# A change to a kernel

A Trainium2 kernel in raw Bass. Each change is traced through the code before it is run; then its result is given, and at the end why.

## The inputs

From the reference program:

~~~python
kernel_name = 'mk_prb_d1_jaxref_r4_7d77a6'
~~~

The reference program's inputs, by name, type and shape:

~~~text
L0_attn_queries: float32 [4, 1024, 256]
L0_attn_Wq: float32 [256, 1024]
L0_attn_Wkv: float32 [256, 2048]
L0_attn_Wout: float32 [1024, 256]
L0_attn_bout: float32 [256]
L0_ffn_w_gate: float32 [704, 256]
L0_ffn_w_up: float32 [704, 256]
L0_ffn_w_down: float32 [256, 704]
~~~

## The kernel

This version passes the check below. Parts that the changes do not touch are left out, as marked.

~~~python
from contextlib import ExitStack
import numpy as np
import concourse.bass as bass
from concourse import mybir
F32 = mybir.dt.float32
F32R = mybir.dt.float32r
I32 = mybir.dt.int32
ALU = mybir.AluOpType
ACT = mybir.ActivationFunctionType
AX = mybir.AxisListType
P = 128
BATCH, SEQ, D = 4, 1024, 256
HEADS, DH, ROT = 16, 64, 32
INNER = HEADS * DH
FF = 704
BLOCK16 = 16
TOK = BATCH * SEQ
TILES = TOK // P
DC = D // P
FT = -(-FF // P)
FPAD = FT * P
FH = FF // 2
PAIRS = INNER // P
STEPS = BATCH * PAIRS
QT = SEQ // P
WP = 3 * P
GRP = 4
GCOL = GRP * P
SCALE = DH ** -0.5
EPS = 1e-5
EXPONENT = 0x7F800000
ROUND_AT = 1.5 * 2.0 ** 22
TIE_DOWN = 1.0 + 2.0 ** -21
HI, LO = 0, 1
PARTS = ((HI, HI), (LO, HI), (HI, LO))
class Chain:
    def __init__(self, eng, sem):
        self.eng, self.sem, self.base, self.n = eng, sem, 0, 0
    def turn(self, base):
        self.base, self.n = base, 0
# ... lines 41 to 43 left out
    def wait(self):
        self.eng.wait_ge(self.sem, self.base + self.n)
    def link(self, ins, beside=None):
# ... lines 47 to 50 left out
def blocks(ap):
    return ap.rearrange("p (n c) -> p n c", c=BLOCK16)
def spread(ap):
    return ap.unsqueeze(2).to_broadcast([P, ap.shape[1], BLOCK16])
# ... lines 55 to 83 left out
SCALE_OPS = 4
X_OPS = SCALE_OPS + 2
H_OPS = SCALE_OPS + 3
def weights_part(nc, sb, psum, sem, io, kept):
# ... lines 88 to 105 left out
    turned, high_out, low_out = sem("w_turned"), sem("w_high_out"), sem("w_low_out")
# ... lines 107 to 119 left out
    with nc.Block() as block:
        @block.sync
        def _(sp):
            full = FF // P
            for w, name in enumerate(("w_gate", "w_up")):
                rows = w_in[:, w, :].rearrange("p (t k) -> p t k", k=D)
                sp.dma_start(rows[:, 0:full, :],
                             io[name][0:full * P, :].rearrange("(t p) k -> p t k", p=P)).then_inc(w_ff_in[w], 16)
                sp.dma_start(rows[0:FF - full * P, full, :], io[name][full * P:FF, :]).then_inc(w_ff_in[w], 16)
            sp.dma_start(wd_in[:, :].rearrange("p (o k) -> p o k", o=DC)[:, :, 0:FF],
                         io["w_down"].rearrange("(o p) k -> p o k", p=P)).then_inc(w_ff_in[2], 16)
            sp.dma_start(ident[:, :], io["tables"][:, 0:P]).then_inc(tables_in, 16)
            sp.dma_start(x_all[:, :].rearrange("p (t d) -> p t d", d=D),
                         io["x"].rearrange("(t p) d -> p t d", p=P)).then_inc(x_in, 16)
            sp.dma_start(kept["bout"][:, :].rearrange("p (t d) -> p t d", d=D)[:, 0, :],
                         io["bout"].partition_broadcast(P)).then_inc(tables_in, 16)
            sp.dma_start(kept["rope"][:, :], io["tables"][:, P:]).then_inc(tables_in, 16)
            sp.dma_start(wo_in[:, :].rearrange("p (c n) -> p c n", c=PAIRS),
                         io["Wout"].rearrange("(c p) n -> p c n", p=P)).then_inc(wo_loaded, 16)
            for pr in range(PAIRS):
                u = pr % 2
                if pr >= 2:
                    sp.wait_ge(wp_low, pr - 1)
                sp.dma_start(wp_in[:, u, :], io["w_pairs"][pr]).then_inc(wp_loaded[u], 16)
                if pr >= 1:
                    sp.wait_ge(wp_low, pr)
                    sp.dma_start(io["wp_scratch"][pr - 1], wp_hl[:, 1 - u, :, :].bitcast(F32)).then_inc(wp_stored[1 - u], 16)
            sp.wait_ge(wp_low, PAIRS)
            sp.dma_start(io["wp_scratch"][PAIRS - 1], wp_hl[:, 1, :, :].bitcast(F32)).then_inc(wp_stored[1], 16)
            for u in range(2):
                sp.wait_ge(wp_stored[u], 16 * PAIRS // 2)
            sp.wait_ge(tables_in, 48)
        @block.gpsimd
        def _(pool):
            used, full = FF % P, FF // P
            nc.gpsimd.memset(w_in[used:P, :, full * D:FT * D], 0.0).then_inc(pads, 1)
            pool.wait_ge(pads, 1)
            nc.gpsimd.memset(wd_in[:, :].rearrange("p (o k) -> p o k", o=DC)[:, :, FF:FPAD], 0.0).then_inc(pads, 1)
            for pr in range(PAIRS):
                u = pr % 2
                pool.wait_ge(wp_high, pr + 1)
                nc.gpsimd.tensor_tensor(wp_hl[:, u, LO, :], wp_in[:, u, :], wp_hl[:, u, HI, :].bitcast(F32),
                                        ALU.subtract).then_inc(wp_low, 1)
            pool.wait_ge(wo_high, 1)
            nc.gpsimd.tensor_tensor(wo[:, LO, :], wo_in[:, :], wo[:, HI, :].bitcast(F32), ALU.subtract)
        @block.vector
        def _(dve):
            chain = Chain(dve, chain_s)
            def low_parts(n):
                dve.wait_ge(high_out, n + 1)
                for src, dst in outputs(n, *units[n]):
                    last = nc.vector.tensor_tensor(dst[LO], src, dst[HI].bitcast(F32), ALU.subtract)
                last.then_inc(low_out, 1)
            def statistics(k):
                if k == 0:
                    dve.wait_ge(x_in, 16)
                for t in range(GRP * k, GRP * (k + 1)):
                    nc.vector.bn_stats(stats[:, t, :], x_all[:, t * D:(t + 1) * D]).then_inc(stats_done, 1)
            dve.wait_ge(pads, 2)
            beside = [lambda k=k: statistics(k) for k in range(TILES // GRP)]
            for w in range(2):
                dve.wait_ge(w_ff_in[w], 32)
                block_scales(nc, chain, w_in[:, w, :], tmp)
                round_blocks(nc, chain, w_in[:, w, :], wq8[:, w, :], tmp).then_inc(quantised, 1)
                if w == 1:
                    low_parts(0)
                    low_parts(1)
            dve.wait_ge(w_ff_in[2], 16)
            block_scales(nc, chain, wd_in[:, :], tmp, beside[0:4])
            low_parts(2)
            low_parts(3)
            round_blocks(nc, chain, wd_in[:, :], wd8[:, :], tmp, beside[4:8]).then_inc(quantised, 1)
            dve.wait_ge(tables_in, 48)
            for t in range(1, GRP):
                nc.vector.tensor_copy(kept["bout"][:, t * D:(t + 1) * D], kept["bout"][:, 0:D])
            dve.wait_ge(stats_done, TILES)
            v = nc.vector
            even, odd = stats[:, :, 1], stats[:, :, 4]
            total, diff, spread, var, root = (a[:, :] for a in ln)
            chain.link(v.tensor_tensor(total, even, odd, ALU.add))
            chain.link(v.tensor_scalar(mean[:, :], total, 0.5, None, ALU.mult))
            chain.link(v.tensor_tensor(diff, even, odd, ALU.subtract))
            chain.link(v.tensor_tensor(spread, stats[:, :, 2], stats[:, :, 5], ALU.add))
            chain.link(v.scalar_tensor_tensor(out=diff, in0=diff, scalar=0.25, in1=diff, op0=ALU.mult, op1=ALU.mult))
            chain.link(v.scalar_tensor_tensor(out=var, in0=spread, scalar=1.0 / D, in1=diff, op0=ALU.mult, op1=ALU.add))
            v.tensor_scalar(var, var, EPS, None, ALU.add).then_inc(var_ready, 1)
            dve.wait_ge(sd_ready, 1)
            chain.link(v.reciprocal(root, root))
            chain.link(v.tensor_tensor(total, root, root, ALU.mult))
            chain.link(v.scalar_tensor_tensor(out=total, in0=total, scalar=-0.5, in1=var, op0=ALU.mult, op1=ALU.mult))
            chain.link(v.scalar_tensor_tensor(out=rstd[:, :], in0=total, scalar=1.5, in1=root, op0=ALU.add, op1=ALU.mult))
            for n in range(4, len(units)):
                low_parts(n)
        @block.scalar
        def _(act):
            def high_parts(n):
                act.wait_ge(turned, n + 1)
                for src, dst in outputs(n, *units[n]):
                    last = nc.scalar.activation(dst[HI], src, ACT.Copy)
                last.then_inc(high_out, 1)
            def high_pair(pr):
                u = pr % 2
                act.wait_ge(wp_loaded[u], 16 * (pr // 2 + 1))
                if pr >= 2:
                    act.wait_ge(wp_stored[u], 16 * (pr // 2))
                nc.scalar.activation(wp_hl[:, u, HI, :], wp_in[:, u, :], ACT.Copy).then_inc(wp_high, 1)
            for pairs, tiles in (((0, 1), (0, 1)), ((2, 3), (2, 3)), ((4, 5, 6, 7), ())):
                for pr in pairs:
                    high_pair(pr)
                for n in tiles:
                    high_parts(n)
            act.wait_ge(wo_loaded, 16)
            nc.scalar.activation(wo[:, HI, :], wo_in[:, :], ACT.Copy).then_inc(wo_high, 1)
            for n in range(4, len(units)):
                high_parts(n)
            act.wait_ge(var_ready, 1)
            nc.scalar.activation(ln[4][:, :], ln[3][:, :], ACT.Sqrt).then_inc(sd_ready, 1)
        @block.tensor
        def _(pe):
            pe.wait_ge(tables_in, 48)
            for n, (kind, w, c) in enumerate(units):
                pe.wait_ge(quantised, w + 1 if kind == "gu" else 3)
                if n >= 2:
                    pe.wait_ge(low_out, n - 1)
                dst = ps[n % 2]
                if kind == "gu":
                    for t in range(FT):
                        last = nc.tensor.transpose(dst[:, t * P:(t + 1) * P],
                                                   wq8[:, w, t * D + c * P:t * D + (c + 1) * P], ident[:, :])
                else:
                    for j in range(c, min(c + 4, FT)):
                        for o in range(DC):
                            at = (j - c) * D + o * P
                            last = nc.tensor.transpose(dst[:, at:at + P],
                                                       wd8[:, o * FPAD + j * P:o * FPAD + (j + 1) * P], ident[:, :])
                last.then_inc(turned, 1)
def ffn_part(nc, sb, psum, sem, io, kept):
    NG = TILES // GRP
# ... lines 258 to 297 left out
    def ahead(g, k):
        return type(g) is not int or g + k < NG
    def h_tmp(t):
        return tmp[0], scales[:, t % 2, :], *tmp[2:]
    def x_parts(t):
        for to, c0 in ((xnT, 0), (xqT, 2 * P)):
            yield to[:, t], x_ps[:, c0:c0 + 2 * P].rearrange("p (c n) -> p c n", c=DC)
    with nc.Block() as block:
        @block.vector
        def _(dve):
# ... lines 308 to 337 left out
            def low_h(n):
                dve.wait_ge(h_high, n + 1)
                nc.vector.tensor_tensor(hT[:, LO, :, :], turn[:, 0:FPAD].rearrange("p (c n) -> p c n", c=FT),
                                        hT[:, HI, :, :].bitcast(F32), ALU.subtract).then_inc(h_low, 1)
            def add_rest(g, u, t):
                dve.wait_ge(down_done, g * GRP + t + 1)
                dve.wait_ge(bias_added, g + 1)
                if not (type(g) is int and g * GRP + t < 2):
                    dve.wait_ge(res_stored[t % 2], 16 * (g * 2 + t // 2))
                nc.vector.tensor_tensor(res[:, t % 2, :], down_ps[:, 0:D], xb[:, u, t * D:(t + 1) * D],
                                        ALU.add).then_inc(res_ready, 1)
            def group(g, u):
                chain.turn(first_ops + g * GRP * H_OPS)
                for t in range(GRP):
                    n = g * GRP + t
                    early = type(n) is int and n < 2
                    later = []
                    if t == 0 and ahead(g, 2):
# ... lines 356 to 366 left out
                    if not early:
                        low_h(n - 2)
                    if not (type(n) is int and n == 0):
                        dve.wait_ge(hq_ready, n)
                    scaled, masked, bounded, summed, _, _ = round_steps(nc.vector, nc.vector, h[:, :], hq[:, 0:FF], h_tmp(t))
# ... lines 372 to 400 left out
        def _(pool):
            chain = Chain(pool, pool_chain)
            def x_steps_of(g, u):
                scaled, _, _, added, rounded, last = round_steps(nc.gpsimd, nc.vector, xn[:, u, :], xq[:, u, :], xtmp)
                def scale():
                    pool.wait_ge(x_steps, X_OPS * (g - 1) + SCALE_OPS)
                    scaled().then_inc(y_ready, 1)
                def add_and_subtract():
                    chain.turn((g - 1) * 2)
                    pool.wait_ge(x_steps, X_OPS * g)
                    chain.link(added())
                    chain.link(rounded())
                return scale, add_and_subtract, lambda: last().then_inc(group_ready, 1)
            def round_h(n, t):
                *_, rounded, last = round_steps(nc.gpsimd, nc.vector, h[:, :], hq[:, 0:FF], h_tmp(t))
                pool.wait_ge(h_summed, n + 1)
                rounded().then_inc(h_rounded, 1)
                if not (type(n) is int and n == 0):
                    pool.wait_ge(h_turned, n)
                pool.wait_ge(h_rounded, n + 1)
                last().then_inc(hq_ready, 1)
            def bias(g, u):
                nc.gpsimd.tensor_tensor(xb[:, u, :], x_all[:, bass.ds(g * GRP * D, GRP * D)], kept["bout"][:, :],
                                        ALU.add).then_inc(bias_added, 1)
            def group(g, u):
                x_work = x_steps_of(g + 2, u) if ahead(g, 2) else (None,) * 3
                for t in range(GRP):
                    if t == GRP - 1 and ahead(g, 1) and not (type(g) is int and g == 0):
                        pool.wait_ge(res_ready, g * GRP)
                    if t and x_work[t - 1]:
                        x_work[t - 1]()
                    if t == GRP - 1 and ahead(g, 1):
                        bias(g + 1, 1 - u)
                    round_h(g * GRP + t, t)
            for work in x_steps_of(1, 1):
                work()
            bias(0, 0)
            groups(pool, group)
        @block.scalar
        def _(act):
            def high_x(n, t):
                act.wait_ge(x_turned, n + 1)
                if t == 0 and not (type(n) is int and n == 0):
                    act.wait_ge(xn_stored, 4 * n)
                for to, src in x_parts(t):
                    ins = nc.scalar.activation(to[:, HI], src, ACT.Copy)
                ins.then_inc(x_high, 1)
            def high_h(n):
                act.wait_ge(h_turned, n + 1)
                if not (type(n) is int and n == 0):
                    act.wait_ge(down_done, n)
                nc.scalar.activation(hT[:, HI, :, :], turn[:, 0:FPAD].rearrange("p (c n) -> p c n", c=FT),
                                     ACT.Copy).then_inc(h_high, 1)
            def silu(n):
                act.wait_ge(gate_up, n + 1)
                if not (type(n) is int and n == 0):
                    act.wait_ge(h_done, n)
                nc.scalar.activation(sg[:, :].rearrange("p (a n) -> p a n", a=2), gate_ps[:, :, 0:FH],
                                     ACT.Silu).then_inc(silu_done, 1)
            def group(g, u):
                for t in range(GRP):
                    n = g * GRP + t
                    if t + 1 < GRP or ahead(g, 1):
                        silu(n + 1)
                    if ahead(g, 1):
                        high_x(n + GRP, t)
                    if not (type(n) is int and n == 0):
                        high_h(n - 1)
            for t in range(GRP):
                high_x(t, t)
            silu(0)
            groups(act, group)
            high_h(TILES - 1)
        @block.tensor
        def _(pe):
            def turn_x(n, u, t):
                if not (type(n) is int and n == 0):
                    pe.wait_ge(x_low, n)
                for i, src in enumerate((xn, xq)):
                    for c in range(DC):
                        ins = nc.tensor.transpose(x_ps[:, (DC * i + c) * P:(DC * i + c + 1) * P],
                                                  src[:, u, t * D + c * P:t * D + (c + 1) * P], ident[:, :])
                ins.then_inc(x_turned, 1)
            def gate_and_up(n, t):
                pe.wait_ge(x_low, n + 1)
                for w, ps in enumerate((gate_ps, up_ps)):
                    if not (type(n) is int and n == 0):
                        pe.wait_ge(h_done if w else silu_done, n)
                    for a in range(2):
                        k = 0
                        for xs, ws in PARTS:
                            for c in range(DC):
                                ins = nc.tensor.matmul(ps[:, a, 0:FH], xqT[:, t, xs, c, :],
                                                       wgT[:, ws, c, w, a * FH:(a + 1) * FH],
                                                       start=k == 0, stop=k == 3 * DC - 1)
                                k += 1
                ins.then_inc(gate_up, 1)
            def turn_h(n):
                pe.wait_ge(hq_ready, n + 1)
                for j in range(FT):
                    ins = nc.tensor.transpose(turn[:, j * P:(j + 1) * P], hq[:, j * P:(j + 1) * P], ident[:, :])
                ins.then_inc(h_turned, 1)
            def down(n):
                pe.wait_ge(h_low, n + 1)
                if not (type(n) is int and n == 0):
                    pe.wait_ge(res_ready, n)
                k = 0
                for hs, ws in PARTS:
                    for j in range(FT):
                        ins = nc.tensor.matmul(down_ps[:, 0:D], hT[:, hs, j, :], wdT[:, ws, j * D:(j + 1) * D],
                                               start=k == 0, stop=k == 3 * FT - 1)
                        k += 1
                ins.then_inc(down_done, 1)
            def group(g, u):
                for t in range(GRP):
# ... lines 516 to 518 left out
                    if ahead(g, 1):
                        if t == 0:
                            pe.wait_ge(group_ready, g + 1)
                        turn_x(n + GRP, 1 - u, t)
                    if not (type(n) is int and n < 2):
                        down(n - 2)
                    if not (type(n) is int and n == 0):
                        turn_h(n - 1)
            pe.wait_ge(pad_zero, 1)
# ... lines 528 to 536 left out
        def _(sp):
            def store_x(g):
                sp.wait_ge(x_low, (g + 1) * GRP)
                sp.dma_start(io["xn_scratch"][bass.ds(g * GRP, GRP)].rearrange("t p n -> p t n"),
                             xnT[:, :, :, :, :].rearrange("p t h c n -> p t (h c n)").bitcast(F32)).then_inc(xn_stored, 16)
            def group(g, more):
                for t in range(GRP):
                    n = g * GRP + t
                    if more and t == GRP - 2:
                        store_x(g + 1)
                    sp.wait_ge(res_ready, n + 1)
                    sp.dma_start(io["part_scratch"][bass.ds(n, 1)].rearrange("t p n -> p (t n)"),
                                 res[:, t % 2, :]).then_inc(res_stored[t % 2], 16)
            store_x(0)
            with sp.Fori(0, NG - 1) as g:
                group(g, True)
            group(NG - 1, False)
            sp.wait_ge(xn_stored, 16 * NG)
            for u in range(2):
                sp.wait_ge(res_stored[u], 16 * TILES // 2)
def attention_part(nc, sb, psum, sem, io, kept):
    ident, rope = kept["ident"], kept["rope"]
    xT = sb("xT", [P, QT, 2, DC, P], F32R)
    w = [sb(f"w{i}", [P, 2, DC, WP], F32R) for i in range(2)]
    q_hl = [sb(f"q_hl{i}", [P, 2, SEQ], F32R) for i in range(2)]
    k_hi = [sb(f"k_hi{i}", [P, 2, SEQ], F32R) for i in range(2)]
    k_lo = [sb(f"k_lo{i}", [P, 2, SEQ], F32R) for i in range(2)]
    v_hl = [sb(f"v_hl{i}", [P, QT, 2, 2, DH], F32R) for i in range(2)]
    prob = [sb(f"prob{i}", [P, SEQ], F32) for i in range(2)]
    pT = [sb(f"pT{i}", [P, 2, QT, GCOL], F32R) for i in range(2)]
    ab = sb("ab", [P, 2, 4, 2, ROT], F32)
    yrot = sb("yrot", [P, 2, 4, 2, DH], F32)
    neg_max = sb("neg_max", [P, 2], F32)
    sums = sb("sums", [P, 2 * GRP], F32)
    inv_sum = sb("inv_sum", [P, 2 * GRP], F32)
    lowsum = sb("lowsum", [DH, GCOL], F32)
    o_raw = sb("o_raw", [P, 2, GCOL], F32)
    inv_row = sb("inv_row", [P, 2, GCOL], F32)
    o_norm = sb("o_norm", [P, 2, GCOL], F32)
    s_ps = [psum(f"s_ps{i}", [P, 2, 512], F32) for i in range(2)]
    t_ps = [psum(f"t_ps{i}", [P, 512], F32) for i in range(2)]
    o_ps = psum("o_ps", [P, 512], F32)
    a_ps = psum("a_ps", [P, 512], F32)
    x_loaded = [sem(f"x_loaded{t}") for t in range(QT)]
    w_loaded = [sem(f"w_loaded{i}") for i in range(2)]
    scored, max_done, exp_done = sem("scored"), sem("max_done"), sem("exp_done")
    turned, high_out, low_out = sem("p_turned"), sem("p_high_out"), sem("p_low_out")
    pv_done, low_moved, o_added, normed = sem("pv_done"), sem("low_moved"), sem("o_added"), sem("normed")
    inv_done, inv_stored = sem("inv_done"), sem("inv_stored")
    inv_spread = [sem(f"inv_spread{i}") for i in range(2)]
    o_stored = [sem(f"o_stored{i}") for i in range(2)]
    projected, products, rotated, passed = sem("projected"), sem("products"), sem("rotated"), sem("passed")
    v_high, v_low = sem("v_high"), sem("v_low")
    qk_turned, qk_high, qk_low = sem("qk_turned"), sem("qk_high"), sem("qk_low")
    PROJECT = {slot: t for t, slot in enumerate((0, 1, 3, 5, 7, 9, 10, 11))}
    TURN = {slot: t for t, slot in enumerate((2, 4, 6, 8, 10, 11, 12, 13))}
    LAST_TURN = max(TURN)
    assert LAST_TURN < 2 * QT - 2
    def turn_at(i, last):
        if i not in TURN or last:
            return None
        return 0 if i == LAST_TURN else 1 if i in PROJECT or i + 1 == LAST_TURN else 2
    def so_far(slots, i):
        return sum(slot <= i for slot in slots)
    def group_of(first, gg, back):
        return not first or gg >= back
    def steps(eng, half_step):
        half_step(0, 0, True, False)
        half_step(1, 1, False, False)
        with eng.Fori(1, STEPS // 2 - 1) as n:
            half_step(n * 2, 0, False, False)
            half_step(n * 2 + 1, 1, False, False)
        half_step(STEPS - 2, 0, False, False)
        half_step(STEPS - 1, 1, False, True)
    def q_view(ap):
        return ap[:, 0:2 * P].rearrange("p (c n) -> p c n", c=2)
    def k_view(ap):
        return ap[:, 2 * P:4 * P].rearrange("p (c n) -> p c n", c=2)
    with nc.Block() as block:
        @block.tensor
        def _(pe):
            def project(s, a, t):
                pe.wait_ge(x_loaded[t], 16 * (s + 1))
                pe.wait_ge(w_loaded[a], 8 * (s - a) + 16)
                if not (type(s) is int and s == 0 and t == 0):
                    pe.wait_ge(v_low, s * QT + t)
                k = 0
                for xs, ws in PARTS:
                    for c in range(DC):
                        ins = nc.tensor.matmul(a_ps[:, 0:WP], xT[:, t, xs, c, :], w[a][:, ws, c, :],
                                               start=k == 0, stop=k == 3 * DC - 1)
                        k += 1
                ins.then_inc(projected, 1)
            def turn(s, t, bank):
                pe.wait_ge(rotated, s * QT + t + 1)
                pe.wait_ge(passed, s * QT + t + 1)
                for c in range(4):
                    ins = nc.tensor.transpose(bank[:, c * P:(c + 1) * P],
                                              yrot[:, t % 2, c, :, :].rearrange("p k d -> p (k d)"), ident[:, :])
                ins.then_inc(qk_turned, 1)
            def turn_beside(s, t, projections):
                pe.wait_ge(v_low, s * QT + projections)
                pe.wait_ge(qk_low, s * QT + t)
                turn(s, t, a_ps)
            def scores(a, i, at):
                for half in range(2):
                    for n, k in enumerate((k_hi[a], k_lo[a])):
                        ins = nc.tensor.matmul(s_ps[at % 2][:, half, :], q_hl[a][:, i // QT, (i % QT) * P:(i % QT + 1) * P],
                                               k[:, i // QT, half * 512:(half + 1) * 512], start=n == 0, stop=n == 1)
                ins.then_inc(scored, 1)
            def values(first_step, s, gg, j, va, head, buf):
                if j == 0:
                    pe.wait_ge(low_out, 32 * s + 8 * gg)
                    if group_of(first_step, gg, 2):
                        pe.wait_ge(o_added, 4 * s + gg - 1)
                for kt in (2 * j, 2 * j + 1):
                    for part in (HI, LO):
                        ins = nc.tensor.matmul(o_ps[:, :], v_hl[va][:, kt, head, :, :].rearrange("p h d -> p (h d)"),
                                               pT[buf][:, part, kt, :], start=kt == 0 and part == HI,
                                               stop=kt == QT - 1 and part == LO)
                ins.then_inc(pv_done, 1)
            def half_step(s, a, first, last):
                for i in range(2 * QT):
                    pe.wait_ge(exp_done, 16 * s + i + 1)
                    if i < 2 * QT - 2:
                        scores(a, i + 2, i)
                    elif not last:
                        if i == 2 * QT - 2:
                            pe.wait_ge(qk_low, (s + 2) * QT)
                        scores(1 - a, i + 2 - 2 * QT, i)
                    for half in range(3):
                        if half == turn_at(i, last):
                            turn_beside(s + 1, TURN[i], so_far(PROJECT, i - 1))
                        if half == 2:
                            break
                        if not (first and i == 0):
                            pe.wait_ge(low_out, 32 * s + 2 * (i - 1) + half + 1)
                        for k in range(4):
                            kt = 4 * half + k
                            ins = nc.tensor.transpose(t_ps[half][:, k * P:(k + 1) * P],
                                                      prob[i % 2][:, kt * P:(kt + 1) * P], ident[:, :])
                        ins.then_inc(turned, 1)
                    gg, j = divmod(i, GRP)
                    if group_of(first, gg, 1):
                        va, head = (a, (gg - 1) // 2) if gg else (1 - a, 1)
                        values(first, s, gg, j, va, head, (gg + 1) % 2)
                    if i in PROJECT and not last:
                        pe.wait_ge(qk_low, (s + 1) * QT + so_far(TURN, i))
                        project(s + 1, 1 - a, PROJECT[i])
            project(0, 0, 0)
            for t in range(QT):
                if t + 1 < QT:
                    project(0, 0, t + 1)
                if t >= 2:
                    pe.wait_ge(qk_low, t - 1)
                turn(0, t, t_ps[t % 2])
            pe.wait_ge(qk_low, QT)
            scores(0, 0, 0)
            scores(0, 1, 1)
            steps(pe, half_step)
            for j in range(GRP):
                values(False, STEPS, 0, j, 1, 1, 1)
        @block.scalar
        def _(act):
            def split_v(s, a, t, first):
                act.wait_ge(projected, s * QT + t + 1)
                plain = a_ps[:, 0:4 * DH].rearrange("p (c k n) -> p c k n", c=4, k=1)[:, :, :, ROT:DH]
                nc.scalar.activation(yrot[:, t % 2, :, :, ROT:DH], plain.to_broadcast([P, 4, 2, DH - ROT]),
                                     ACT.Copy).then_inc(passed, 1)
                if not first:
                    act.wait_ge(pv_done, 16 * (s - 1) + t // 2 - 3)
                nc.scalar.activation(v_hl[a][:, t, :, HI, :], a_ps[:, 2 * P:3 * P].rearrange("p (c n) -> p c n", c=2),
                                     ACT.Copy).then_inc(v_high, 1)
            def split_qk(s, a, t, bank):
                act.wait_ge(qk_turned, s * QT + t + 1)
                nc.scalar.activation(q_hl[a][:, :, t * P:(t + 1) * P], q_view(bank), ACT.Copy, scale=SCALE)
                nc.scalar.activation(k_hi[a][:, :, t * P:(t + 1) * P], k_view(bank), ACT.Copy).then_inc(qk_high, 1)
            def exponent(n, i):
                act.wait_ge(max_done, n)
                nc.scalar.activation(prob[i % 2][:, :], s_ps[i % 2][:, :, :].rearrange("p a n -> p (a n)"), ACT.Exp,
                                     bias=neg_max[:, i % 2:i % 2 + 1],
                                     accum_out=sums[:, i % 8:i % 8 + 1]).then_inc(exp_done, 1)
            def move_low(groups):
                act.wait_ge(pv_done, groups * GRP)
                nc.scalar.activation(lowsum[:, :], o_ps[DH:P, :], ACT.Copy).then_inc(low_moved, 1)
            def half_step(s, a, first, last):
                for i in range(2 * QT):
                    gg, j = divmod(i, GRP)
                    if j == 0 and group_of(first, gg, 2):
                        move_low(4 * s + gg - 1)
                    if not (last and i == 2 * QT - 1):
                        exponent(16 * s + i + 2, i + 1)
                    for half in range(3):
                        if half == turn_at(i, last):
                            split_qk(s + 1, 1 - a, TURN[i], a_ps)
                        if half == 2:
                            break
                        act.wait_ge(turned, 32 * s + 2 * i + half + 1)
                        nc.scalar.activation(pT[gg % 2][:, HI, 4 * half:4 * half + 4, j * P:(j + 1) * P],
                                             t_ps[half][:, :].rearrange("p (k n) -> p k n", k=4),
                                             ACT.Copy).then_inc(high_out, 1)
                    if i in PROJECT and not last:
                        split_v(s + 1, 1 - a, PROJECT[i], first)
            split_v(0, 0, 0, True)
            for t in range(QT):
                if t + 1 < QT:
                    split_v(0, 0, t + 1, True)
                split_qk(0, 0, t, t_ps[t % 2])
            exponent(1, 0)
            steps(act, half_step)
            move_low(4 * STEPS - 1)
            move_low(4 * STEPS)
        @block.vector
        def _(dve):
            def rotate(s, a, t):
                dve.wait_ge(v_high, s * QT + t + 1)
                cs = rope[:, t * 2 * ROT:(t + 1) * 2 * ROT].rearrange("p (k c n) -> p k c n", k=1, c=2)
                src = a_ps[:, 0:4 * DH].rearrange("p (c k n) -> p c k n", c=4, k=1)
                nc.vector.tensor_tensor(ab[:, t % 2, :, :, :], src[:, :, :, 0:ROT].to_broadcast([P, 4, 2, ROT]),
                                        cs.to_broadcast([P, 4, 2, ROT]), ALU.mult).then_inc(products, 1)
                nc.vector.tensor_tensor(v_hl[a][:, t, :, LO, :], a_ps[:, 2 * P:3 * P].rearrange("p (c n) -> p c n", c=2),
                                        v_hl[a][:, t, :, HI, :].bitcast(F32), ALU.subtract).then_inc(v_low, 1)
            def split_qk(s, a, t, bank):
                dve.wait_ge(qk_high, s * QT + t + 1)
                q = q_hl[a][DH:P, :, t * P:(t + 1) * P]
                nc.vector.scalar_tensor_tensor(out=q, in0=q_view(bank)[DH:P], scalar=SCALE, in1=q.bitcast(F32),
                                               op0=ALU.mult, op1=ALU.subtract)
                nc.vector.tensor_tensor(k_lo[a][:, :, t * P:(t + 1) * P], k_view(bank),
                                        k_hi[a][:, :, t * P:(t + 1) * P].bitcast(F32), ALU.subtract).then_inc(qk_low, 1)
            def maximum(n, i):
                dve.wait_ge(scored, n)
                nc.vector.tensor_reduce(neg_max[:, i % 2:i % 2 + 1], s_ps[i % 2][:, :, :], axis=AX.XY, op=ALU.max,
                                        negate=True).then_inc(max_done, 1)
            def add_low(groups, head, buf, free):
                dve.wait_ge(low_moved, groups)
                if free:
                    dve.wait_ge(normed, groups - 2)
                nc.vector.tensor_tensor(o_raw[head * DH:(head + 1) * DH, buf, :], o_ps[0:DH, :], lowsum[:, :],
                                        ALU.add).then_inc(o_added, 1)
            def invert(groups, buf, free):
                dve.wait_ge(exp_done, GRP * groups)
                if free:
                    dve.wait_ge(normed, groups - 2)
                nc.vector.reciprocal(inv_sum[:, buf * GRP:(buf + 1) * GRP],
                                     sums[:, buf * GRP:(buf + 1) * GRP]).then_inc(inv_done, 1)
            def half_step(s, a, first, last):
                for i in range(2 * QT):
                    gg, j = divmod(i, GRP)
                    if j == 0:
                        if group_of(first, gg, 2):
                            add_low(4 * s + gg - 1, (gg // 2 + 1) % 2, gg % 2, group_of(first, gg, 4))
                        if group_of(first, gg, 1):
                            invert(4 * s + gg, (gg + 1) % 2, group_of(first, gg, 3))
                    if not (last and i >= 2 * QT - 2):
                        maximum(16 * s + i + 3, i)
                    if turn_at(i, last) in (0, 1):
                        split_qk(s + 1, 1 - a, TURN[i], a_ps)
                    for half in range(2):
                        dve.wait_ge(high_out, 32 * s + 2 * i + half + 1)
                        to = pT[gg % 2][:, :, 4 * half:4 * half + 4, j * P:(j + 1) * P]
                        nc.vector.tensor_tensor(to[:, LO], t_ps[half][:, :].rearrange("p (k n) -> p k n", k=4),
                                                to[:, HI].bitcast(F32), ALU.subtract).then_inc(low_out, 1)
                    if turn_at(i, last) == 2:
                        split_qk(s + 1, 1 - a, TURN[i], a_ps)
                    if i in PROJECT and not last:
                        rotate(s + 1, 1 - a, PROJECT[i])
            rotate(0, 0, 0)
            for t in range(QT):
                if t + 1 < QT:
                    rotate(0, 0, t + 1)
                split_qk(0, 0, t, t_ps[t % 2])
            maximum(1, 0)
            maximum(2, 1)
            steps(dve, half_step)
            add_low(4 * STEPS - 1, 1, 0, True)
            invert(4 * STEPS, 1, True)
            add_low(4 * STEPS, 1, 1, True)
        @block.gpsimd
        def _(pool):
            def add_products(s, t):
                pool.wait_ge(products, s * QT + t + 1)
                pairs = ab[:, t % 2, :, :, :].rearrange("p c k (j e) -> p c k j e", e=2)
                out = yrot[:, t % 2, :, :, 0:ROT].rearrange("p c k (j e) -> p c k j e", e=2)
                for e in range(2):
                    cos, sin = pairs[:, :, 0:1, :, e], pairs[:, :, 1:2, :, 1 - e]
                    twice = [P, 4, 2, ROT // 2]
                    ins = nc.gpsimd.tensor_tensor(out[:, :, :, :, e], cos.to_broadcast(twice), sin.to_broadcast(twice), ALU.add)
                ins.then_inc(rotated, 1)
                pool.wait_ge(rotated, s * QT + t + 1)
            def normalise(groups, head, buf, loads, free):
                pool.wait_ge(o_added, groups)
                pool.wait_ge(inv_spread[buf], 16 * loads)
                if free:
                    pool.wait_ge(o_stored[buf], 16 * (loads - 1))
                rows = slice(head * DH, (head + 1) * DH)
                nc.gpsimd.tensor_tensor(o_norm[rows, buf, :], o_raw[rows, buf, :], inv_row[rows, buf, :],
                                        ALU.mult).then_inc(normed, 1)
                pool.wait_ge(normed, groups)
            def half_step(s, a, first, last):
                for i in range(2 * QT):
                    gg, j = divmod(i, GRP)
                    if j == 0 and group_of(first, gg, 2):
                        normalise(4 * s + gg - 1, (gg // 2 + 1) % 2, gg % 2, 2 * s + gg // 2, group_of(first, gg, 4))
                    if i in PROJECT and not last:
                        add_products(s + 1, PROJECT[i])
            for t in range(QT):
                add_products(0, t)
            steps(pool, half_step)
            normalise(4 * STEPS - 1, 1, 0, 2 * STEPS, True)
            normalise(4 * STEPS, 1, 1, 2 * STEPS, True)
        @block.sync
        def _(sp):
# ... lines 849 to 851 left out
            def load_x(at, t):
                sp.dma_start(xT[:, t, :, :, :].rearrange("p h c n -> p (h c n)").bitcast(F32),
                             io["xn_scratch"][bass.ds(at, 1)].rearrange("t p n -> p (t n)")).then_inc(x_loaded[t], 16)
            def spread(groups, buf, head):
                sp.wait_ge(inv_done, groups)
                sp.dma_start(io["inv_scratch"][buf].rearrange("(j p) -> p j", p=P),
                             inv_sum[:, buf * GRP:(buf + 1) * GRP],
                             allow_slow_non_contiguous=True).then_inc(inv_stored, 16)
                sp.wait_ge(inv_stored, 16 * groups)
                sp.dma_start(inv_row[head * DH:(head + 1) * DH, buf, :],
                             io["inv_scratch"][buf].partition_broadcast(DH)).then_inc(inv_spread[buf], 16)
            def store(groups, s, head, buf):
                sp.wait_ge(normed, groups)
                sp.dma_start(io["o_scratch"][bass.ds(s, 1), head * DH:(head + 1) * DH, buf * GCOL:(buf + 1) * GCOL].rearrange("s p n -> p (s n)"),
                             o_norm[head * DH:(head + 1) * DH, buf, :]).then_inc(o_stored[buf], 16)
            def half_step(n, a, first, more):
                s = n * 2 + a
                if more:
                    w_at, x_at = (n + 1) * 2 % PAIRS + a, [(n + 1) // (PAIRS // 2) * QT + t for t in range(QT)]
                    if type(n) is not int:
                        w_at, x_at = sp.snap(w_at), [sp.snap(x) for x in x_at]
                if more:
                    sp.wait_ge(projected, QT * (s + 1))
                    load_w(w_at, a)
                for gg in range(4):
                    if group_of(first, gg, 1):
                        spread(4 * s + gg, (gg + 1) % 2, (gg - 1) // 2 % 2)
                    if more:
                        for t in (2 * gg, 2 * gg + 1):
                            sp.wait_ge(projected, QT * (s + 1) + t + 1)
                            load_x(x_at[t], t)
                    if group_of(first, gg, 2):
                        store(4 * s + gg - 1, s if gg >= 2 else s - 1, (gg // 2 + 1) % 2, gg % 2)
            for a in range(2):
                load_w(a, a)
# ... lines 887 to 903 left out
def output_part(nc, sb, psum, sem, io, kept):
    wo = kept["wo"]
    o_in = [sb(f"o_in{i}", [P, PAIRS, GCOL], F32) for i in range(2)]
    o_hl = [sb(f"o_hl{i}", [P, 2, PAIRS, GCOL], F32R) for i in range(2)]
    rest = [sb(f"rest{i}", [P, GRP, D], F32) for i in range(2)]
    out = [sb(f"out{i}", [P, GRP, D], F32) for i in range(2)]
# ... lines 910 to 920 left out
    with nc.Block() as block:
        @block.sync
        def _(sp):
            def load(b, u, first):
                if not first:
                    sp.wait_ge(o_low, GRP * (b * 2 + u - 1))
                sp.dma_start(o_in[u][:, :, :], io["o_scratch"][bass.ds(b * PAIRS, PAIRS), :, u * GCOL:(u + 1) * GCOL]
                             .rearrange("s p n -> p s n")).then_inc(o_loaded[u], 16)
                if not first:
                    sp.wait_ge(out_ready, GRP * (b * 2 + u - 1))
                sp.dma_start(rest[u][:, :, :], io["part_scratch"][bass.ds((b * 2 + u) * GRP, GRP)]
                             .rearrange("t p n -> p t n")).then_inc(rest_loaded[u], 16)
            def store(b, u):
                sp.wait_ge(out_ready, GRP * (b * 2 + u + 1))
                sp.dma_start(io["out"][bass.ds((b * 2 + u) * GRP, GRP)].rearrange("t p n -> p t n"),
                             out[u][:, :, :]).then_inc(stored[u], 16)
            load(0, 0, True)
            load(0, 1, True)
            with sp.Fori(0, BATCH - 1) as b:
                for u in range(2):
                    load(b + 1, u, False)
                    store(b, u)
            store(BATCH - 1, 0)
            store(BATCH - 1, 1)
            for u in range(2):
                sp.wait_ge(stored[u], 16 * BATCH)
        @block.scalar
        def _(act):
            def step(b, u, first):
                act.wait_ge(o_loaded[u], 16 * (b + 1))
                if not first:
                    act.wait_ge(mult_done, GRP * (b * 2 + u - 1))
                for t in range(GRP):
                    nc.scalar.activation(o_hl[u][:, HI, :, t * P:(t + 1) * P], o_in[u][:, :, t * P:(t + 1) * P],
                                         ACT.Copy).then_inc(o_high, 1)
            turns(act, step)
        @block.vector
        def _(dve):
            def split(n, u):
                for t in range(GRP):
                    cols = slice(t * P, (t + 1) * P)
                    dve.wait_ge(o_high, n * GRP + t + 1)
                    nc.vector.tensor_tensor(o_hl[u][:, LO, :, cols], o_in[u][:, :, cols],
                                            o_hl[u][:, HI, :, cols].bitcast(F32), ALU.subtract).then_inc(o_low, 1)
            def sums(b, u, first):
                dve.wait_ge(rest_loaded[u], 16 * (b + 1))
                if not first:
                    dve.wait_ge(stored[u], 16 * b)
                for t in range(GRP):
                    dve.wait_ge(mult_done, (b * 2 + u) * GRP + t + 1)
                    nc.vector.tensor_tensor(out[u][:, t, :], ps[t][:, 0:D], rest[u][:, t, :], ALU.add).then_inc(out_ready, 1)
            split(0, 0)
            split(1, 1)
            sums(0, 0, True)
            split(2, 0)
            sums(0, 1, True)
            split(3, 1)
            sums(1, 0, False)
            with dve.Fori(2, BATCH) as b:
                split(b * 2, 0)
                sums(b - 1, 1, False)
                split(b * 2 + 1, 1)
                sums(b, 0, False)
            sums(BATCH - 1, 1, False)
        @block.tensor
        def _(pe):
            def step(b, u, first):
                for t in range(GRP):
                    pe.wait_ge(o_low, (b * 2 + u) * GRP + t + 1)
                    if not (first and u == 0):
                        pe.wait_ge(out_ready, (b * 2 + u - 1) * GRP + t + 1)
                    k = 0
                    for os, ws in PARTS:
                        for c in range(PAIRS):
                            ins = nc.tensor.matmul(ps[t][:, 0:D], o_hl[u][:, os, c, t * P:(t + 1) * P],
                                                   wo[:, ws, c * D:(c + 1) * D], start=k == 0, stop=k == 3 * PAIRS - 1)
                            k += 1
                    ins.then_inc(mult_done, 1)
            turns(pe, step)
def build(nc, io):
    with ExitStack() as whole:
        def keep(name, shape, dt):
            return whole.enter_context(nc.sbuf_tensor(name, shape, dt))
        def sem(name):
            return whole.enter_context(nc.semaphore(name))
# ... lines 1006 to 1010 left out
        def part(body):
            with ExitStack() as ctx:
                body(nc,
                     lambda name, shape, dt: ctx.enter_context(nc.sbuf_tensor(name, shape, dt)),
                     lambda name, shape, dt: ctx.enter_context(nc.psum_tensor(name, shape, dt)),
                     sem, io, kept)
        with ExitStack() as early:
            def hold(name, shape, dt):
                kept[name] = early.enter_context(nc.sbuf_tensor(name, shape, dt))
# ... lines 1020 to 1036 left out
def kernel(L0_attn_queries, L0_attn_Wq, L0_attn_Wkv, L0_attn_Wout, L0_attn_bout, L0_ffn_w_gate, L0_ffn_w_up, L0_ffn_w_down):
# ... lines 1038 to 1055 left out
    io = {k[len("in_"):]: nc.dram_tensor(k, a.shape, F32, kind="ExternalInput").ap() for k, a in arrays.items()}
    io["out"] = nc.dram_tensor("out", (TILES, P, D), F32, kind="ExternalOutput").ap()
    io["wp_scratch"] = nc.dram_tensor("wp_scratch", (PAIRS, P, 2, DC * WP), F32).ap()
    io["xn_scratch"] = nc.dram_tensor("xn_scratch", (TILES, P, 2 * DC * P), F32).ap()
    io["part_scratch"] = nc.dram_tensor("part_scratch", (TILES, P, D), F32).ap()
    io["o_scratch"] = nc.dram_tensor("o_scratch", (STEPS, P, SEQ), F32).ap()
    io["inv_scratch"] = nc.dram_tensor("inv_scratch", (2, GCOL), F32).ap()
# ... lines 1063 to 1066 left out
~~~

## The check

Each version is built for the chip and then run in the instruction-level simulator with its race detector on. The run must end, and the outputs must be finite and agree with the reference within bounds. A version can fail by a data race, a semaphore race, a deadlock, NaN or inf, wrong values, a read of memory that it has not written, or a refusal by the build. The simulator fills memory that was never written with NaN and refuses most reads of bytes that still belong to an earlier tile. The race detector takes semaphore waits and drains, with what follows from them, as order. Queue order serves between TensorE's matmuls and transposes, except in the row-tile case below; on another engine it does not order a compute instruction's write after an earlier compute instruction's read, whatever the distance. It also counts as data races, when nothing orders them, two engines on one PSUM bank and 32-partition quadrant, reads included; two matmuls from different row tiles of one tiling mode into one bank and quadrant; and two Pool instructions in which different Q7 cores both read or both write the same 16 partitions, the cores being counted from each operand's start partition. A wait on an engine's compute instruction covers its earlier compute instructions. Most reads of SBUF or PSUM bytes last written under another tensor's name are refused, padding included.

## Change 1, to the kernel above

~~~diff
--- before.py
+++ after.py
@@ -561,9 +561,9 @@
     q_hl = [sb(f"q_hl{i}", [P, 2, SEQ], F32R) for i in range(2)]
     k_hi = [sb(f"k_hi{i}", [P, 2, SEQ], F32R) for i in range(2)]
     k_lo = [sb(f"k_lo{i}", [P, 2, SEQ], F32R) for i in range(2)]
-    v_hl = [sb(f"v_hl{i}", [P, QT, 2, 2, DH], F32R) for i in range(2)]
+    v = [sb(f"v{i}", [P, QT, 2, DH], F32) for i in range(2)]
     prob = [sb(f"prob{i}", [P, SEQ], F32) for i in range(2)]
-    pT = [sb(f"pT{i}", [P, 2, QT, GCOL], F32R) for i in range(2)]
+    pT = [sb(f"pT{i}", [P, QT, GCOL], F32) for i in range(2)]
     ab = sb("ab", [P, 2, 4, 2, ROT], F32)
     yrot = sb("yrot", [P, 2, 4, 2, DH], F32)
     neg_max = sb("neg_max", [P, 2], F32)
@@ -580,13 +580,13 @@
     x_loaded = [sem(f"x_loaded{t}") for t in range(QT)]
     w_loaded = [sem(f"w_loaded{i}") for i in range(2)]
     scored, max_done, exp_done = sem("scored"), sem("max_done"), sem("exp_done")
-    turned, high_out, low_out = sem("p_turned"), sem("p_high_out"), sem("p_low_out")
+    turned, first_out, second_out = sem("p_turned"), sem("p_first_out"), sem("p_second_out")
     pv_done, low_moved, o_added, normed = sem("pv_done"), sem("low_moved"), sem("o_added"), sem("normed")
     inv_done, inv_stored = sem("inv_done"), sem("inv_stored")
     inv_spread = [sem(f"inv_spread{i}") for i in range(2)]
     o_stored = [sem(f"o_stored{i}") for i in range(2)]
     projected, products, rotated, passed = sem("projected"), sem("products"), sem("rotated"), sem("passed")
-    v_high, v_low = sem("v_high"), sem("v_low")
+    v_copied = sem("v_copied")
     qk_turned, qk_high, qk_low = sem("qk_turned"), sem("qk_high"), sem("qk_low")
     PROJECT = {slot: t for t, slot in enumerate((0, 1, 3, 5, 7, 9, 10, 11))}
     TURN = {slot: t for t, slot in enumerate((2, 4, 6, 8, 10, 11, 12, 13))}
@@ -619,7 +619,7 @@
                 pe.wait_ge(x_loaded[t], 16 * (s + 1))
                 pe.wait_ge(w_loaded[a], 8 * (s - a) + 16)
                 if not (type(s) is int and s == 0 and t == 0):
-                    pe.wait_ge(v_low, s * QT + t)
+                    pe.wait_ge(products, s * QT + t)
                 k = 0
                 for xs, ws in PARTS:
                     for c in range(DC):
@@ -635,7 +635,7 @@
                                               yrot[:, t % 2, c, :, :].rearrange("p k d -> p (k d)"), ident[:, :])
                 ins.then_inc(qk_turned, 1)
             def turn_beside(s, t, projections):
-                pe.wait_ge(v_low, s * QT + projections)
+                pe.wait_ge(products, s * QT + projections)
                 pe.wait_ge(qk_low, s * QT + t)
                 turn(s, t, a_ps)
             def scores(a, i, at):
@@ -646,14 +646,13 @@
                 ins.then_inc(scored, 1)
             def values(first_step, s, gg, j, va, head, buf):
                 if j == 0:
-                    pe.wait_ge(low_out, 32 * s + 8 * gg)
+                    pe.wait_ge(first_out, 16 * s + 4 * gg)
+                    pe.wait_ge(second_out, 16 * s + 4 * gg)
                     if group_of(first_step, gg, 2):
                         pe.wait_ge(o_added, 4 * s + gg - 1)
-                for kt in (2 * j, 2 * j + 1):
-                    for part in (HI, LO):
-                        ins = nc.tensor.matmul(o_ps[:, :], v_hl[va][:, kt, head, :, :].rearrange("p h d -> p (h d)"),
-                                               pT[buf][:, part, kt, :], start=kt == 0 and part == HI,
-                                               stop=kt == QT - 1 and part == LO)
+                for side in range(2):
+                    ins = nc.tensor.matmul(o_ps[side * DH:(side + 1) * DH, :], v[va][:, 2 * j + side, head, :],
+                                           pT[buf][:, 2 * j + side, :], start=j == 0, stop=j == GRP - 1)
                 ins.then_inc(pv_done, 1)
             def half_step(s, a, first, last):
                 for i in range(2 * QT):
@@ -670,7 +669,7 @@
                         if half == 2:
                             break
                         if not (first and i == 0):
-                            pe.wait_ge(low_out, 32 * s + 2 * (i - 1) + half + 1)
+                            pe.wait_ge(second_out if half else first_out, 16 * s + i)
                         for k in range(4):
                             kt = 4 * half + k
                             ins = nc.tensor.transpose(t_ps[half][:, k * P:(k + 1) * P],
@@ -705,8 +704,8 @@
                                      ACT.Copy).then_inc(passed, 1)
                 if not first:
                     act.wait_ge(pv_done, 16 * (s - 1) + t // 2 - 3)
-                nc.scalar.activation(v_hl[a][:, t, :, HI, :], a_ps[:, 2 * P:3 * P].rearrange("p (c n) -> p c n", c=2),
-                                     ACT.Copy).then_inc(v_high, 1)
+                nc.scalar.activation(v[a][:, t, :, :], a_ps[:, 2 * P:3 * P].rearrange("p (c n) -> p c n", c=2),
+                                     ACT.Copy).then_inc(v_copied, 1)
             def split_qk(s, a, t, bank):
                 act.wait_ge(qk_turned, s * QT + t + 1)
                 nc.scalar.activation(q_hl[a][:, :, t * P:(t + 1) * P], q_view(bank), ACT.Copy, scale=SCALE)
@@ -731,10 +730,11 @@
                             split_qk(s + 1, 1 - a, TURN[i], a_ps)
                         if half == 2:
                             break
-                        act.wait_ge(turned, 32 * s + 2 * i + half + 1)
-                        nc.scalar.activation(pT[gg % 2][:, HI, 4 * half:4 * half + 4, j * P:(j + 1) * P],
-                                             t_ps[half][:, :].rearrange("p (k n) -> p k n", k=4),
-                                             ACT.Copy).then_inc(high_out, 1)
+                        if half == 0:
+                            act.wait_ge(turned, 32 * s + 2 * i + 1)
+                            nc.scalar.activation(pT[gg % 2][:, 0:4, j * P:(j + 1) * P],
+                                                 t_ps[0][:, :].rearrange("p (k n) -> p k n", k=4),
+                                                 ACT.Copy).then_inc(first_out, 1)
                     if i in PROJECT and not last:
                         split_v(s + 1, 1 - a, PROJECT[i], first)
             split_v(0, 0, 0, True)
@@ -749,13 +749,11 @@
         @block.vector
         def _(dve):
             def rotate(s, a, t):
-                dve.wait_ge(v_high, s * QT + t + 1)
+                dve.wait_ge(v_copied, s * QT + t + 1)
                 cs = rope[:, t * 2 * ROT:(t + 1) * 2 * ROT].rearrange("p (k c n) -> p k c n", k=1, c=2)
                 src = a_ps[:, 0:4 * DH].rearrange("p (c k n) -> p c k n", c=4, k=1)
                 nc.vector.tensor_tensor(ab[:, t % 2, :, :, :], src[:, :, :, 0:ROT].to_broadcast([P, 4, 2, ROT]),
                                         cs.to_broadcast([P, 4, 2, ROT]), ALU.mult).then_inc(products, 1)
-                nc.vector.tensor_tensor(v_hl[a][:, t, :, LO, :], a_ps[:, 2 * P:3 * P].rearrange("p (c n) -> p c n", c=2),
-                                        v_hl[a][:, t, :, HI, :].bitcast(F32), ALU.subtract).then_inc(v_low, 1)
             def split_qk(s, a, t, bank):
                 dve.wait_ge(qk_high, s * QT + t + 1)
                 q = q_hl[a][DH:P, :, t * P:(t + 1) * P]
@@ -791,11 +789,9 @@
                         maximum(16 * s + i + 3, i)
                     if turn_at(i, last) in (0, 1):
                         split_qk(s + 1, 1 - a, TURN[i], a_ps)
-                    for half in range(2):
-                        dve.wait_ge(high_out, 32 * s + 2 * i + half + 1)
-                        to = pT[gg % 2][:, :, 4 * half:4 * half + 4, j * P:(j + 1) * P]
-                        nc.vector.tensor_tensor(to[:, LO], t_ps[half][:, :].rearrange("p (k n) -> p k n", k=4),
-                                                to[:, HI].bitcast(F32), ALU.subtract).then_inc(low_out, 1)
+                    dve.wait_ge(turned, 32 * s + 2 * i + 2)
+                    nc.vector.tensor_copy(pT[gg % 2][:, 4:8, j * P:(j + 1) * P],
+                                          t_ps[1][:, :].rearrange("p (k n) -> p k n", k=4)).then_inc(second_out, 1)
                     if turn_at(i, last) == 2:
                         split_qk(s + 1, 1 - a, TURN[i], a_ps)
                     if i in PROJECT and not last:
~~~

### Trace

1. Hunks in order.
- SBUF: `v_hl` (F32R, high and low) becomes `v` [P, QT, 2, DH] F32. `pT` becomes [P, QT, GCOL] F32. Both shrink.
- Semaphores: `high_out`/`low_out` become `first_out`/`second_out`. `v_high`/`v_low` become `v_copied`.
- `project` and `turn_beside` wait on `products` instead of `v_low`.
- `values`: two fp32 matmuls per call, to `o_ps[0:64]` and `o_ps[64:128]`.
- The PE transposes wait on `second_out if half else first_out`, 16s+i.
- ACT `split_v` writes `v`. ACT drains only `t_ps[0]` into `pT` 0:4.
- DVE `rotate` loses the low part. DVE drains only `t_ps[1]` into `pT` 4:8, waiting on `turned` 32s+2i+2.

2. Are the new matmuls legal, and do they give the same sum? lhsT `v[va][:, 2j+side, head, :]` is 128x64 and rhs is 128x512, both F32. The output is 64 partitions starting at 0 or 64, 512 fp32, one 2 KiB bank. The Trainium skill's PSUM page says `first_mm` clears bits per bank and 32-partition quadrants written. Side 0 clears quadrants 0-1 and side 1 clears 2-3, so neither start disturbs the other. Both use the same rows, so these are column tiles on disjoint partitions, which may share a bank. Side 0 sums even kt, side 1 odd kt. `move_low` copies the upper half and `add_low` adds the lower half, giving the whole sum.

3. Does `values` read complete operands? Group gg-1 ends at slot 4gg-1. By then `first_out` and `second_out` are each 16s+4gg, the awaited value. For s=0, gg=1 both are 4; at the tail s=STEPS, gg=0 both are 16*STEPS. For `v`: ACT increments `v_copied`, `rotate` waits `v_copied` s*QT+t+1, then increments `products`. In the prologue `turn(0, 7, ...)` waits `rotated` 8, which the Pool gives after `products` 8. In later steps `turn_beside` at slot 13 waits `products` for all 8 projections. The v data is ordered before its reads.

4. Can `split_v` overwrite `v` too early? pv_done after slot i of current step s' is 16s'+i-3. The wait is `16 * (s - 1) + t // 2 - 3`, the count after slot t//2. In gg=0 that slot reads tiles 2j and 2j+1, so tile t has just been used. The increment sits on side 1, and matmuls complete in program order. Order holds.

5. Bank `a_ps`: DVE reads in `rotate` only after `v_copied`, so ACT has finished. `project` waits `products` and, in steady state, `qk_low`. No overlap of engines there. Banks `t_ps`: half 0 is now ACT's, half 1 DVE's. Refilling at slot i needs 16s+i, the count after slot i-1. In step 0, slot 0, the earlier `pe.wait_ge(qk_low, QT)` covers the prologue use.

6. WAR on `pT[gg % 2]`: ACT at slot 4gg has `move_low(4*s+gg-1)`, waiting pv_done 4(4s+gg-1), which includes group gg-2. DVE's `add_low` waits `low_moved` of the same number. For step 0, gg 0 and 1, the buffers are fresh. Both writers are ordered.

7. Other things the removed DVE wait on `high_out` carried: `neg_max[i%2]` is rewritten after `scored`, which PE issues after `exp_done` 16s+i+1, so the reader is done. `sums`: exponent 4gg+4 waits the max issued at DVE slot 4gg+2, after `invert` at 4gg. Both hold without `high_out`.

8. What did ACT's removed wait, `turned` 32s+2i+2, carry? ACT's `exponent(16*s+i+2, i+1)` in slot i writes `prob[(i+1)%2]`, the buffer PE's slot i-1 transposes read, both halves. ACT formerly waited for both. Now it waits `turned` 32s+2(i-1)+1, half 0 only. Is the half 1 read ordered before the overwrite by something else?

9. Candidate: `act.wait_ge(max_done, n)` with n=16s+i+2. That maximum is issued by DVE in slot i-1, before DVE's `turned` wait there. It awaits `scored` 16s+i+2, from `scores(a, i+1, i-1)` at the start of PE slot i-1, ahead of both transposes. It does not cover half 1 of slot i-1.

10. Candidate: work at the end of ACT's slot i-1. In slots 0, 1, 3, 5, 7, 9, 10, 11 `split_v` waits `projected`, and PE projects after both halves: covered. In slots 2, 4, 6, 8 `turn_at` returns 2, and `split_qk` waits `qk_turned` from a turn after half 1: covered. These accidentally close most slots when not `last`.

11. Slot 12, not last: 13 is LAST_TURN, so `turn_at(12)` is 1, and 12 is not in PROJECT. PE does half 0, `turn_beside`, then half 1 reading `prob[0][:, 512:1024]`. ACT waits `turned` 32s+25 and `qk_turned`, both before half 1. In slot 13 (j=1, no `move_low`) ACT runs `exponent(16s+15, 14)`, writing all of `prob[0]`, with max_done 16s+15 coming from DVE slot 12 before its drain. No wait reaches back to `turned` 32s+26. ACT's write and PE's read are unordered.

12. Further places: slot 13 has `turn_at` 0, so exponent(15) in slot 14 writes `prob[1]` against slot 13's half 1. Slot 14 has no project or turn, leaving slot 15's exponent open likewise. Slot 15 closes through `move_low` in the next slot 0, pv_done 16(s+1)-4. In the last step no project or turn exists, so slots with j not 0 are generally open.

13. Counts for deadlock: every wait is at a value its producer reaches in earlier program positions, and nothing circular appears. Space shrinks. The build should accept it.

14. Forecast: the arithmetic and counts of the new scheme look right, but the removed ACT wait on half 1 leaves `prob` overwritten by `ACT.Exp` with no order after PE's second-half transposes, first at slots 12/13 of step 0. The ordering is absent on every schedule, so the race detector should report a data race.

Verdict before the run: it fails with a data race (chance of passing: 4 in 100).

### Result

The version failed with a data race.

~~~text
RaceCondition: Single-core race (core 0)
WRITE(prob0) without proper synchronization with prior op READ(prob0) which is PE instruction #2033, but this WRITE is only synchronized with PE instructions through #2032.
Prior Instruction I-4042 :  PE Matmult wait:S[p_second_out]>=12 out=[dt.float32@t_ps1_set:[[512, 128], [1, 128]]] in=[dt.float32@ident_set:[[128, 128], [1, 128]], dt.float32@prob0_set+512:[[1024, 128], [1, 128]]] start_tensor_calc=True stop_tensor_calc=True is_transpose=True tile_size=(128, 128) tile_position=(0, 0) 
Current Instruction I-6415 : ACT Activation wait:S[max_done]>=15 out=[dt.float32@prob0_set:[[1024, 128], [1, 1024]], dt.float32@sums_set+6:[[8, 128], [1, 1]]] in=[dt.float32@s_ps0_set:[[1024, 128], [1, 1024]], dt.float32@neg_max_set:[[2, 128], [1, 1]], 1, 0] func=ActivationFunctionType.Exp  update:S[exp_done]++1
~~~

## Trying a fix

Step 11 found this: PE #2033 reads `prob0`+512 in slot 12 (`p_second_out`>=12), and `exponent(15, 14)` (`max_done`>=15, `sums`+6) overwrites it. ACT must again await `turned` for both halves, which also closes step 12's places; its copy stays half 0 only.

~~~diff
--- before.py
+++ after.py
@@ -731,6 +731,6 @@
                         if half == 2:
                             break
+                        act.wait_ge(turned, 32 * s + 2 * i + half + 1)
                         if half == 0:
-                            act.wait_ge(turned, 32 * s + 2 * i + 1)
                             nc.scalar.activation(pT[gg % 2][:, 0:4, j * P:(j + 1) * P],
                                                  t_ps[0][:, :].rearrange("p (k n) -> p k n", k=4),
~~~

Before `exponent` runs in slot i+1, ACT has waited for `turned` 32s+2i+2, so every read of that `prob` buffer is finished, in the last step too. The wait stands after `split_qk` in slots where `turn_at` is 0 or 1, so PE's second half needs nothing that ACT holds back. The counts on `pT`, `v` and `a_ps` hold on recount. The remaining risk is the 64-column fp32 matmuls, which the race may have hidden. Chance of passing: 90 in 100.

The patched version passed the check.

The pass confirms that ACT's missing wait was the fault; the patched version was not run on a chip. The patch cures it by restoring one deleted wait at its former place, redundant where step 10 found other order. ACT may no longer start the next exponent before PE's second half, but the split of the drains stays. The feared 64-column fp32 matmuls passed too. The same wait covers the open slots of step 12, though no run tested those alone.

## Why change 1 failed

The rule comes from the check's text: a write needs order, through semaphore waits or drains and what follows from them, after an earlier read of the same bytes on another engine. Before the change, ACT's wait for half 1, there to guard its read of `t_ps[1]`, also guarded the reuse of `prob`. The Trainium skill's overview calls unsynchronised access by independent engines a real hazard, so a chip could transpose overwritten probabilities (not run).

The trace in hindsight. Step 11 decided it and holds: it names the very pair of accesses in the message, and steps 8 and 9 rightly lead to it. The further open places of step 12 follow from the code, but the message shows only the place of step 11.

The patched version keeps the column-tiled `values` matmuls, the `v` reuse count and the `products` waits, so its pass supports steps 2 to 7 under this checker. The verdict rested on no left-out line.

To carry over. When a change deletes a wait, as here in dividing the draining of a producer's two halves between two engines, list what the deleted wait also protected, here the reuse of `prob`, and check every slot, since other work may order most slots and leave a few open.
